# A change to a kernel

A Trainium2 kernel in raw Bass. Each change is traced through the code before it is run; then its result is given, and at the end why.

## The inputs

From the reference program:

~~~python
kernel_name = 'mk_xattn_ffn_d4_seqx_r4_b090d6'
~~~

The reference program's inputs, by name, type and shape:

~~~text
x: float32 [2, 1024, 256]
ctx_1024: float32 [2, 77, 256]
fside_Bx16xSxS2_0: float32 [2, 16, 1024, 77]
mask_Bx1xS2_ik0: int32 [2, 1, 77]
mask_Bx1xSxS2_bf0: bool [2, 1, 1024, 77]
L0_xattn_Wq: float32 [1024, 256]
L0_xattn_bq: float32 [1024]
L0_xattn_Wk: float32 [1024, 256]
L0_xattn_bk: float32 [1024]
L0_xattn_Wv: float32 [1024, 256]
L0_xattn_bv: float32 [1024]
L0_xattn_Wo: float32 [256, 1024]
L0_xattn_bo: float32 [256]
L0_ffn_W_in: float32 [256, 1024]
L0_ffn_b_in: float32 [1024]
L0_ffn_W_out: float32 [1024, 256]
L0_ffn_b_out: float32 [256]
L1_xattn_Wq: float32 [256, 256]
L1_xattn_Wk: float32 [256, 256]
L1_xattn_Wv: float32 [256, 256]
L1_xattn_Wo: float32 [256, 256]
L1_xattn_W1: float32 [1024, 256]
L1_xattn_b1: float32 [1024]
L1_xattn_W2: float32 [256, 1024]
L1_xattn_b2: float32 [256]
L1_xattn_g1: float32 [256]
L1_xattn_be1: float32 [256]
L1_xattn_g2: float32 [256]
L1_xattn_be2: float32 [256]
L1_ffn_ln1_g: float32 [256]
L1_ffn_ln1_b: float32 [256]
L1_ffn_w_qkv: float32 [256, 768]
L1_ffn_b_qkv: float32 [768]
L1_ffn_w_o: float32 [256, 256]
L1_ffn_b_o: float32 [256]
L1_ffn_ln2_g: float32 [256]
L1_ffn_ln2_b: float32 [256]
L1_ffn_gate_w: float32 [256, 8]
L1_ffn_gate_b: float32 [8]
L1_ffn_W1: float32 [8, 256, 1024]
L1_ffn_b1: float32 [8, 1024]
L1_ffn_W2: float32 [8, 1024, 256]
L1_ffn_b2: float32 [8, 256]
L2_ffn_Wg: float32 [256, 8]
L2_ffn_bg: float32 [8]
L2_ffn_W1: float32 [8, 256, 1024]
L2_ffn_b1: float32 [8, 1024]
L2_ffn_W2: float32 [8, 1024, 256]
L2_ffn_b2: float32 [8, 256]
L3_xattn_wq: float32 [256, 256]
L3_xattn_bq: float32 [256]
L3_xattn_wk: float32 [256, 256]
L3_xattn_bk: float32 [256]
L3_xattn_wv: float32 [256, 256]
L3_xattn_bv: float32 [256]
L3_xattn_wo: float32 [256, 256]
L3_xattn_bo: float32 [256]
L3_ffn_Wr: float32 [256, 8]
L3_ffn_br: float32 [8]
L3_ffn_W1: float32 [8, 256, 1024]
L3_ffn_W2: float32 [8, 1024, 256]
~~~

## The kernel

This version passes the check below. Parts that the changes do not touch are left out, as marked.

~~~python
from contextlib import ExitStack, nullcontext
import concourse.bass as bass
from concourse import mybir
ALU = mybir.AluOpType
ACT = mybir.ActivationFunctionType
F32 = mybir.dt.float32
BF16 = mybir.dt.bfloat16
I32 = mybir.dt.int32
U8 = mybir.dt.uint8
AX = mybir.AxisListType.X
P = 128
BATCH, SEQ, D = 2, 1024, 256
TOK = BATCH * SEQ
NT = TOK // P
KD = D // P
# ... lines 16 to 18 left out
HEADS, DK = 16, 16
FF = 1024
FB = FF // P
EXPERTS = 8
CH = 512
NCH = TOK // CH
ROW = D + EXPERTS
PLACES = (EXPERTS * NT + 2) * P
RING = 4
EPS = 1e-5
# ... lines 29 to 32 left out
class Core:
    def __init__(self, nc, ctx, dram):
        self.nc, self.dram = nc, dram
        sb = lambda name, shape, dt=F32: ctx.enter_context(nc.sbuf_tensor(name, shape, dt))
        self.x = sb("x_resid", [P, NT, D])
        self.rows = sb("x_norm", [P, NT, ROW])
        self.xn = self.rows[:, :, 0:D]
        self.xnT = sb("x_normT", [P, KD, TOK])
        self.ctxT = sb("ctxT_sb", [P, KD, BATCH * KEYS])
        self.ident = sb("ident", [P, P])
        self.ps = ctx.enter_context(nc.psum_tensor("banks", [P, 8, CH], F32))
# ... lines 44 to 47 left out
    def semaphore(self, ctx, name):
# ... lines 49 to 56 left out
def bcast(ap, n):
    return ap.unsqueeze(0).broadcast_to([n] + list(ap.shape))
def load_inputs(core):
    nc, dram = core.nc, core.dram
    core.inputs_in = core.lasting_semaphore("inputs_in")
# ... lines 62 to 64 left out
class Loads:
    def __init__(self, core, ctx, name):
        self.core, self.ctx, self.name = core, ctx, name
        self.arrived, self.total = core.lasting_semaphore(f"{name}_in"), 0
        self.at = {}
    def place(self, n, shape, dt=F32):
# ... lines 71 to 74 left out
    def load(self, n, shape, source, dt=F32):
        self.at[n] = self.ctx.enter_context(self.core.nc.sbuf_tensor(f"{self.name}_{n}", shape, dt))
        self.core.nc.sync.dma_start(self.at[n][:], source).then_inc(self.arrived, 16)
        self.total += 16
    def wait(self, eng):
        eng.wait_ge(self.arrived, self.total)
    def __getitem__(self, n):
        return self.at[n]
def load_affine(core, ctx, name, gain, shift):
    loads = Loads(core, ctx, name)
    loads.load("gain", [P, KD], gain)
    loads.load("shift", [P, KD], shift)
    return loads
def layer_norm(core, name, src, dst, dstT=None, affineT=None, gain=None, shift=None, first=False, fetch=None):
    nc = core.nc
    with ExitStack() as ctx:
        sb = lambda n, shape, dt=F32: ctx.enter_context(nc.sbuf_tensor(f"{name}_{n}", shape, dt))
        sem = lambda n: core.semaphore(ctx, f"{name}_{n}")
        stats, moments = sb("stats", [P, NT, 6]), sb("moments", [P, NT, 2])
        std, rstd = sb("std", [P, NT]), sb("rstd", [P, NT])
        stats_done, moments_done, std_done, rstd_done = sem("stats"), sem("moments"), sem("std"), sem("rstd")
# ... lines 96 to 100 left out
            g_bc, s_bc = sb("gain", [P, D]), sb("shift", [P, D])
        block = core.stage(ctx)
        @block.sync
        def _(sp):
            if fetch is not None:
                fetch(sp)
            if gain is not None:
                sp.dma_start(g_bc[:], bcast(gain, P)).then_inc(gains_in, 16)
                sp.dma_start(s_bc[:], bcast(shift, P)).then_inc(gains_in, 16)
                sp.wait_ge(gains_in, 32)
# ... lines 111 to 147 left out
        def _(act):
            act.wait_ge(moments_done, NT + 1)
            act.activation(std[:], moments[:, :, 1], ACT.Sqrt).then_inc(std_done, 1)
            if dstT is not None:
                if affineT is not None:
                    affineT.wait(act)
                for g in range(NCH):
                    act.wait_ge(transposed, 2 * g + 1)
                    evacuate(act, True, g, 0).then_inc(evacuated, 1)
        if dstT is not None:
            @block.tensor
            def _(pe):
                for g in range(NCH):
                    pe.wait_ge(tile_normed, 4 * g + 4)
                    for k in range(KD):
                        for j in range(4):
                            mm = pe.transpose(core.ps[:, 2 * g + k, j * P:(j + 1) * P],
                                              dst[:, 4 * g + j, k * P:(k + 1) * P], core.ident[:])
                        mm.then_inc(transposed, 1)
# ... lines 167 to 171 left out
        block = core.stage(ctx)
        @block.tensor
        def _(pe):
            for g in range(NCH):
                for k in range(KD):
                    for j in range(4):
                        mm = pe.transpose(core.ps[:, 2 * g + k, j * P:(j + 1) * P],
                                          src[:, 4 * g + j, k * P:(k + 1) * P], core.ident[:])
                    mm.then_inc(transposed, 1)
        @block.vector
        def _(dve):
            for g in range(NCH):
                dve.wait_ge(transposed, 2 * g + 2)
                dve.tensor_copy(dstT[:, 1, g * CH:(g + 1) * CH], core.ps[:, 2 * g + 1, :]).then_inc(evacuated, 1)
        @block.scalar
        def _(act):
            for g in range(NCH):
                act.wait_ge(transposed, 2 * g + 1)
                act.copy(dstT[:, 0, g * CH:(g + 1) * CH], core.ps[:, 2 * g, :]).then_inc(evacuated, 1)
class QueryAttentionWeights:
    def __init__(self, core, ctx):
        self.dram = core.dram
# ... lines 194 to 203 left out
        dram = self.dram
# ... lines 205 to 214 left out
        self.dram = core.dram
        sb = lambda n, shape, dt=F32: ctx.enter_context(core.nc.sbuf_tensor(f"qw_{n}", shape, dt))
        self.loads = Loads(core, ctx, "q")
# ... lines 218 to 223 left out
        self.amax, self.scale, self.inv = sb("amax", [P, 2 * FB]), sb("scale", [P, 2 * FB]), sb("inv", [P, 2 * FB])
    def fetch(self, sp):
        dram = self.dram
# ... lines 227 to 230 left out
def query_softmax_attention(core, w, quant):
    nc, dram, ps = core.nc, core.dram, core.ps
    W = BATCH * KEYS
    SCALE = 64 ** -0.5
    with ExitStack() as ctx:
        sb = lambda n, shape, dt=F32: ctx.enter_context(nc.sbuf_tensor(f"a0_{n}", shape, dt))
        sem = lambda n: core.semaphore(ctx, f"a0_{n}")
# ... lines 238 to 247 left out
        s_mm, chain, bias_ready, exp_done, v_ready, y_mm, y_sb = (
            sem("s_mm"), sem("chain"), sem("bias"), sem("exp"), sem("v"), sem("y_mm"), sem("y_sb"))
        w_in_whole, wT_mm, wT_sb = sem("w_in_whole"), sem("wT_mm"), sem("wT_sb")
        block = core.stage(ctx)
# ... lines 252 to 325 left out
        def _(dve):
# ... lines 327 to 331 left out
            def weight_scales(i, wt):
                half = slice(i * FB, (i + 1) * FB)
# ... lines 334 to 372 left out
def quantised_ffn(core, quant):
    nc, dram, ps = core.nc, core.dram, core.ps
    x, xn, xnT = core.x, core.xn, core.xnT
    with ExitStack() as ctx:
        sb = lambda n, shape, dt=F32: ctx.enter_context(nc.sbuf_tensor(f"q_{n}", shape, dt))
        sem = lambda n: core.semaphore(ctx, f"q_{n}")
        stats, moments = sb("stats", [P, NT, 6]), sb("moments", [P, NT, 2])
        std, rstd = sb("std", [P, NT]), sb("rstd", [P, NT])
# ... lines 381 to 383 left out
        shifted = sb("shifted", [P, 2, KD, CH])
        x_high, x_low = sb("x_high", [P, KD, TOK], BF16), sb("x_low", [P, KD, TOK], BF16)
        hid = sb("hid", [P, FB, TOK])
        hmaxes, hmax = sb("hmaxes", [P, FB * NCH]), sb("hmax", [P, 1])
        stats_done, moments_done, std_done, rstd_done, tile_normed = sem("stats"), sem("moments"), sem("std"), sem("rstd"), sem("normed")
        chain, xT_mm, xT_sb, xmax_done, xred, scales_done, xq_done = (
            sem("chain"), sem("xT_mm"), sem("xT_sb"), sem("xmax"), sem("xred"), sem("scales"), sem("xq"))
        h_mm, h_sb, hred, hmax_done, hq_done, bias_done, y_mm, y_sb = (
            sem("h_mm"), sem("h_sb"), sem("hred"), sem("hmax"), sem("hq"), sem("bias"), sem("y_mm"), sem("y_sb"))
        block = core.stage(ctx)
        @block.gpsimd
        def _(pool):
            pool.wait_ge(xmax_done, NCH + 1)
            pool.partition_all_reduce(xs[:, 0:1], xmax[:, 0:1], P, bass.bass_isa.ReduceOp.max).then_inc(xred, 1)
            pool.wait_ge(tile_normed, NT)
            pool.tensor_tensor(x[:], x[:], quant.b_out[:].unsqueeze(1).broadcast_to([P, NT, D]), ALU.add).then_inc(bias_done, 1)
            pool.wait_ge(hmax_done, FB * NCH + 1)
            pool.partition_all_reduce(hs[:, 0:1], hmax[:, 0:1], P, bass.bass_isa.ReduceOp.max).then_inc(hred, 1)
# ... lines 402 to 497 left out
        def _(act):
            act.wait_ge(moments_done, NT + 1)
            act.activation(std[:], moments[:, :, 1], ACT.Sqrt).then_inc(std_done, 1)
            for g in range(NCH):
                for k in range(KD):
                    act.wait_ge(xT_mm, KD * g + k + 1)
                    act.copy(xnT[:, k, g * CH:(g + 1) * CH], ps[:, 2 * g + k, :]).then_inc(xT_sb, 1)
            act.wait_ge(scales_done, 1)
            for n in range(FB * NCH):
                c, f = n // FB, n % FB
                act.wait_ge(h_mm, n + 1)
                act.activation(hid[:, f, c * CH:(c + 1) * CH], ps[:, n % 4, :], ACT.Gelu, bias=quant.b_in[:, f:f + 1],
                               scale=worth[:, f:f + 1]).then_inc(h_sb, 1)
def load_headed_cross_attention(core, ctx, name, wqT, wkT, wvT, woT, mask=None, bq=None, bk=None, bv=None):
    loads = Loads(core, ctx, name)
# ... lines 513 to 523 left out
def headed_cross_attention(core, name, w, out, bias=None):
    nc, dram, ps = core.nc, core.dram, core.ps
    W = BATCH * KEYS
    HW = 4 * KEYS
    QUADS, QROWS = 4, 2 * DK
    with ExitStack() as ctx:
        sb = lambda n, shape, dt=F32: ctx.enter_context(nc.sbuf_tensor(f"{name}_{n}", shape, dt))
        sem = lambda n: core.semaphore(ctx, f"{name}_{n}")
# ... lines 532 to 556 left out
        s_mm, s_sb, chain, max_done, s_ready, exp_done, pT_mm, pT_sb, sums_done, rs_done, rT_mm, o_mm, oT_sb, y_mm, y_sb = (
            sem(x) for x in ("s_mm", "s_sb", "chain", "max", "s_ready", "exp", "pT_mm", "pT_sb", "sums", "rs", "rT_mm", "o_mm", "oT_sb", "y_mm", "y_sb"))
        block = core.stage(ctx)
        @block.sync
        def _(sp):
            w.wait(sp)
            if bias is not None:
                for t in range(NT):
                    if t >= 3:
                        sp.wait_ge(s_sb, t - 2)
                    sp.dma_start(bt[:, t % 3, :, :], bias[t]).then_inc(bias_in[t % 3], 16)
# ... lines 568 to 594 left out
        def _(dve):
# ... lines 596 to 600 left out
            w.wait(dve)
# ... lines 602 to 634 left out
            def scores(t):
# ... lines 636 to 644 left out
                else:
                    for k in range(KD):
                        half = s[:, i, 8 * k:8 * k + 8, :].rearrange("p (r h) n -> p r h n", r=QUADS)
# ... lines 648 to 660 left out
            def normalise(t):
                dve.wait_ge(o_mm, t + 1)
                dve.wait_ge(rT_sb, t + 1)
                if t >= 2:
                    dve.wait_ge(y_mm, t - 1)
                dve.tensor_tensor(oT[:, t % 2].rearrange("p k n -> p (k n)"), ps[:, 6, 0:KD * P], rsT[:, t % 2, :], ALU.mult).then_inc(oT_sb, 1)
            def add_projection(t):
                dve.wait_ge(y_mm, t + 1)
                dve.tensor_tensor(out[:, t, :], out[:, t, :], ps[:, 7, 0:D], ALU.add).then_inc(y_sb, 1)
# ... lines 670 to 686 left out
        def _(act):
            w.wait(act)
            for n in range(KD * NCH):
                act.wait_ge(q_mm, n + 1)
                out_, in_ = qT[:, n // NCH, (n % NCH) * CH:(n % NCH + 1) * CH], ps[:, 4 + n % 4, :]
                if projection_bias:
                    act.activation(out_, in_, ACT.Identity, bias=bqT[:, n // NCH:n // NCH + 1]).then_inc(q_sb, 1)
# ... lines 694 to 707 left out
            def widen_reciprocals(t):
# ... lines 709 to 711 left out
                act.copy(rs[:, t % 2], rs_one[:, t % 2, :].unsqueeze(2).broadcast_to([P, HEADS, DK])).then_inc(rs_wide, 1)
# ... lines 713 to 728 left out
        def _(pe):
            w.wait(pe)
# ... lines 731 to 751 left out
            pe.wait_ge(q_sb, KD * NCH)
# ... lines 753 to 763 left out
            def turn_reciprocals(t):
                pe.wait_ge(rs_wide, t + 1)
                if t:
                    pe.wait_ge(rT_sb, t)
                    pe.wait_ge(y_sb, t)
# ... lines 769 to 771 left out
            def project(t):
                pe.wait_ge(oT_sb, t + 1)
                if t:
                    pe.wait_ge(y_sb, t)
                for k in range(KD):
                    mm = pe.matmul(ps[:, 7, 0:D], oT[:, t % 2, k, :], w["wo"][:, k, :], start=(k == 0), stop=(k == KD - 1))
                mm.then_inc(y_mm, 1)
# ... lines 779 to 812 left out
def load_plain_cross_attention(core, ctx):
    loads = Loads(core, ctx, "a2")
# ... lines 815 to 817 left out
def plain_cross_attention(core, inputs):
    nc, dram, ps = core.nc, core.dram, core.ps
    with ExitStack() as ctx:
        sb = lambda n, shape, dt=F32: ctx.enter_context(nc.sbuf_tensor(f"a2_{n}", shape, dt))
        sem = lambda n: core.semaphore(ctx, f"a2_{n}")
# ... lines 823 to 827 left out
        s_mm, chain, s_ready, exp_done, rs_done, pT_mm, pT_sb, y_mm, y_sb = (
            sem(x) for x in ("s_mm", "chain", "s_ready", "exp", "rs", "pT_mm", "pT_sb", "y_mm", "y_sb"))
        block = core.stage(ctx)
        PER = 4
        @block.sync
        def _(sp):
            inputs.wait(sp)
        @block.tensor
        def _(pe):
            for t in range(NT):
                for k in range(KD):
                    mm = pe.matmul(ps[:, t // PER, (t % PER) * KEYS:(t % PER + 1) * KEYS], core.xnT[:, k, t * P:(t + 1) * P],
                                   core.ctxT[:, k, (t // 8) * KEYS:(t // 8 + 1) * KEYS], start=(k == 0), stop=(k == KD - 1))
                if t % PER == PER - 1:
                    mm.then_inc(s_mm, 1)
            inputs.wait(pe)
            pe.wait_ge(exp_done, NT)
            for g in range(NT // 4):
                for j in range(4):
                    mm = pe.transpose(ps[0:KEYS, 4 + g, j * P:(j + 1) * P], p[:, 4 * g + j, :], core.ident[:])
                mm.then_inc(pT_mm, 1)
            for t in range(NT):
                pe.wait_ge(pT_sb, t // 4 + 1)
                if t >= 4:
                    pe.wait_ge(y_sb, t - 3)
                pe.matmul(ps[:, t % 4, 0:D], pT[:, t, :], ctx_sb[:, t // 8, :], start=True, stop=True).then_inc(y_mm, 1)
        @block.scalar
        def _(act):
            for t in range(NT):
                act.wait_ge(s_ready, t // 8 + 1)
                act.activation(p[:, t, :], s[:, t, :], ACT.Exp, accum_out=sums[:, t:t + 1]).then_inc(exp_done, 1)
            for g in range(NT // 4):
                act.wait_ge(pT_mm, g + 1)
                act.copy(pT[:, 4 * g:4 * g + 4, :], ps[0:KEYS, 4 + g, :].rearrange("p (t n) -> p t n", n=P)).then_inc(pT_sb, 1)
        @block.vector
        def _(dve):
            count = [0]
            def link(ins):
                count[0] += 1
                ins.then_inc(chain, 1)
                dve.wait_ge(chain, count[0])
            inputs.wait(dve)
            link(dve.tensor_scalar(mf[:], mi[:], NEG, None, ALU.mult))
            for b in range(BATCH):
                dve.wait_ge(s_mm, 2 * b + 2)
                sb_ = s[:, 8 * b:8 * b + 8, :]
                for c in range(2):
                    link(dve.scalar_tensor_tensor(s[:, 8 * b + 4 * c:8 * b + 4 * c + 4, :],
                                                  ps[:, 2 * b + c, 0:PER * KEYS].rearrange("p (t k) -> p t k", k=KEYS),
                                                  D ** -0.5, mf[:, b, :].unsqueeze(1).broadcast_to([P, 4, KEYS]), ALU.mult, ALU.add))
                link(dve.tensor_reduce(mx[:, 8 * b:8 * b + 8], sb_, AX, ALU.max))
                dve.tensor_tensor(sb_, sb_, mx[:, 8 * b:8 * b + 8].unsqueeze(2).broadcast_to([P, 8, KEYS]), ALU.subtract).then_inc(s_ready, 1)
            dve.wait_ge(exp_done, NT)
            link(dve.reciprocal(rs[:], sums[:]))
            for t in range(NT):
# ... lines 883 to 942 stand in the diff
    table = dram["scratch_rows"][0:TOK + 1, :]
    joined = src is not x
    local = kind == "threshold"
    G = {"top2": 2, "threshold": EXPERTS, "top1": 1}[kind]
    S = min(G * NT + EXPERTS, EXPERTS * NT)
    W = NT if local else S
    COLS = G * W if local else W
    with ExitStack() as ctx:
        sb = lambda n, shape, dt=F32: ctx.enter_context(nc.sbuf_tensor(f"{name}_{n}", shape, dt))
        sem = lambda n: core.semaphore(ctx, f"{name}_{n}")
        w1_sb, w2_sb = sb("w1", [P, EXPERTS, KD, FF]), sb("w2", [P, EXPERTS, FB, D])
        b1_sb = sb("b1", [P, EXPERTS, FB]) if b1 is not None else None
        wg_sb, bg_sb, rank = sb("wg", [P, KD, EXPERTS]), sb("bg", [P, EXPERTS]), sb("rank", [P, EXPERTS])
        lane, counting = sb("lane", [P, 1]), sb("counting", [P, EXPERTS * NT + 2])
        if affine is not None:
            g_sb, s_sb = sb("gain", [P, KD]), sb("shift", [P, KD])
        stats, moments = sb("stats", [P, NT, 6]), sb("moments", [P, NT, 2])
        std, rstd = sb("std", [P, NT]), sb("rstd", [P, NT])
        ones_b, before_b, lanes_b = sb("ones_b", [P, P], BF16), sb("before_b", [P, P], BF16), sb("lanes_b", [P, P], BF16)
        tiles_b, back_b = sb("tiles_b", [P, W], BF16), sb("back_b", [P, NT], BF16)
        earlier, pad_row = sb("earlier", [P, EXPERTS, EXPERTS]), sb("pad_row", [1, ROW])
        if not local:
            m1, m2, r1, e2 = (sb(n, [P, NT]) for n in ("m1", "m2", "r1", "e2"))
# ... lines 966 to 973 left out
        weight, row_ids, bias = sb("weight", [P, RING]), sb("row_ids", [P, RING], I32), sb("bias", [P, 2, FB])
# ... lines 975 to 980 left out
        before = y[:, 0, 0:P]
# ... lines 982 to 986 left out
        lane_hits = xnT[:, 0, :].bitcast(BF16).rearrange("p (u t n) -> p u t n", u=2, t=NT)
        if b2 is not None:
# ... lines 989 to 994 left out
        w1_tile = xnT[:].rearrange("p u (k f) -> p u k f", k=KD)
        stats_done, moments_done, std_done, rstd_done, tile_normed = sem("stats"), sem("moments"), sem("std"), sem("rstd"), sem("normed")
        transposed, evac_act, evac_dve, added = sem("transposed"), sem("evac_act"), sem("evac_dve"), sem("added")
        params_in, stored, x_stored, pad_ready, made, x_in = (
            sem("params_in"), sem("stored"), sem("x_stored"), sem("pad_ready"), sem("made"), sem("x_in"))
        expert_in, experts_ready = [sem(f"expert_in{v}") for v in range(4)], sem("experts_ready")
        g_mm, chain, act_in, act_out, w_done, chosen_done, rank_mm = (
            sem("g_mm"), sem("chain"), sem("act_in"), sem("act_out"), sem("w"), sem("chosen"), sem("rank_mm"))
        b2_split, parts_done, lanes_done, table_mm, ids_done = (
            sem("b2_split"), sem("parts"), sem("lanes"), sem("table_mm"), sem("ids"))
        ids_in, ids_seen, tail_in, y_free, y_taken, acc_in = (
            sem("ids_in"), sem("ids_seen"), sem("tail"), sem("y_free"), sem("y_taken"), sem("acc_in"))
        rT_mm, rT_sb, h_mm, hT_sb, y_mm, y_sb, w1_in = (
            sem(n) for n in ("rT_mm", "rT_sb", "h_mm", "hT_sb", "y_mm", "y_sb", "w1_in"))
        y_out = core.lasting_semaphore(f"{name}_y_out")
        rows_in = [core.lasting_semaphore(f"{name}_rows_in{v}") for v in range(RING)]
        block = core.stage(ctx)
        R_BANK, H_BANK, Y_BANK, RANK_BANK, TABLE_BANK = (0, 7), (1, 3), (5, 6), 5, 6
# ... lines 1013 to 1034 left out
        def _(sp):
            for e in range(EXPERTS + 4):
                if e >= 4:
                    sp.wait_ge(expert_in[e % 4], e // 4 * 32)
                    sp.sem_inc(experts_ready, 1)
                if e < EXPERTS:
                    sp.dma_start(w1_sb[:, e, :, :], w1[e].rearrange("(k p) f -> p k f", p=P)).then_inc(expert_in[e % 4], 16)
                    sp.dma_start(w2_sb[:, e, :, :], w2[e].rearrange("(f p) d -> p f d", p=P)).then_inc(expert_in[e % 4], 16)
            sp.wait_ge(acc_in, 1)
            if not last:
                sp.dma_start(x[:], stream.rearrange("(t p) d -> p t d", p=P)).then_inc(x_in, 16)
                sp.wait_ge(x_in, 16)
        @block.gpsimd
        def _(pool):
# ... lines 1049 to 1053 left out
            pool.tensor_copy(ids[:, COLS:COLS + 3], pad_id[:].broadcast_to([P, 3])).then_inc(made, 1)
            pool.wait_ge(params_in, PARAMS)
            pool.tensor_copy(before_b[:], before).then_inc(made, 1)
# ... lines 1057 to 1060 left out
            if b2 is not None:
# ... lines 1062 to 1068 left out
                pool.tensor_tensor(b2_rest, b2_rest, b2_parts[:], ALU.subtract).then_inc(b2_split, 1)
# ... lines 1070 to 1072 left out
                pool.tensor_tensor(b2_rest[0:1], b2_rest[0:1], b2_parts[0:1], ALU.subtract).then_inc(b2_split, 1)
# ... lines 1074 to 1087 left out
            def add_rows(s, u, v, i, last_pair):
# ... lines 1089 to 1092 left out
                pool.wait_ge(y_sb, s + 3)
# ... lines 1094 to 1112 left out
        def _(pe):
# ... lines 1114 to 1160 left out
            def second(s, u, e):
                pe.wait_ge(hT_sb, s * 2 + 5)
                pe.wait_ge(y_sb, s + 1)
# ... lines 1164 to 1169 left out
                mm.then_inc(y_mm, 1)
# ... lines 1171 to 1195 left out
        def _(dve):
# ... lines 1197 to 1209 left out
            for t in range(NT):
                dve.bn_stats(stats[:, t, :], src[:, t, :]).then_inc(stats_done, 1)
            for t in range(NT):
                dve.wait_ge(stats_done, t + 1)
                dve.bn_aggr(moments[:, t, :], stats[:, t, :]).then_inc(moments_done, 1)
            dve.wait_ge(moments_done, NT)
            dve.tensor_scalar(moments[:, :, 1], moments[:, :, 1], EPS, None, ALU.add).then_inc(moments_done, 1)
            dve.wait_ge(std_done, 1)
            dve.reciprocal(rstd[:], std[:]).then_inc(rstd_done, 1)
# ... lines 1219 to 1221 left out
            for t in range(NT):
                dve.tensor_scalar(xn[:, t, :], src[:, t, :], moments[:, t, 0:1], rstd[:, t:t + 1], ALU.subtract, ALU.mult).then_inc(tile_normed, 1)
# ... lines 1224 to 1238 left out
            if kind == "top2":
# ... lines 1240 to 1243 left out
                dve.tensor_tensor(m2[:], m2[:], m1[:], ALU.subtract).then_inc(act_in, 1)
# ... lines 1245 to 1414 left out
def load_projections(core, ctx):
    loads = Loads(core, ctx, "sp")
# ... lines 1417 to 1420 left out
def self_attention(core, w, acc):
    nc, dram, ps = core.nc, core.dram, core.ps
    KT = SEQ // P
    NP = BATCH * HEADS // 2
    with ExitStack() as ctx:
        sb = lambda n, shape, dt=F32: ctx.enter_context(nc.sbuf_tensor(f"sa_{n}", shape, dt))
        sem = lambda n: core.semaphore(ctx, f"sa_{n}")
# ... lines 1428 to 1440 left out
                sem2("mm"), sem2("high"), sem2("rest"), sem2("middle"), sem2("split"), [sem2("stored0"), sem2("stored1")],
# ... lines 1442 to 1448 left out
            def _(sp):
                w.wait(sp)
                def store_steps(m):
                    j, b = 2 + m // 2, m % 2
                    sp.wait_ge(d_split, m + 1)
                    for i in range(PARTS):
                        sp.dma_start(parts_d[i, (j % 2) * P:(j % 2 + 1) * P, b * CH:(b + 1) * CH], part_d[i][:, m % 2, :]).then_inc(d_stored[m % 2], 16)
                for n in range(NQ):
                    j, c = n // NCH, n % NCH
                    sp.wait_ge(split, n + 1)
                    for i in range(PARTS):
                        sp.dma_start(parts[j // 2, i, (j % 2) * P:(j % 2 + 1) * P, c * CH:(c + 1) * CH], part[i][:, n % 2, :]).then_inc(stored[n % 2], 16)
                    if n >= K0 + 3 and n % 2:
                        store_steps((n - K0 - 3) // 2)
                store_steps(3)
                for u in range(2):
                    sp.wait_ge(stored[u], NQ // 2 * 48)
                    sp.wait_ge(d_stored[u], 2 * 48)
            @block.tensor
            def _(pe):
                w.wait(pe)
                for n in range(NQ):
                    j, c = n // NCH, n % NCH
                    if n >= 4:
                        pe.wait_ge(rest_done, n - 3)
                    if n >= K0 + 4:
                        pe.wait_ge(k_sb, n - K0 - 3)
                    for k in range(KD):
                        mm = pe.matmul(ps[:, n % 4, :], wqkv[:, k, j * P:(j + 1) * P], core.xnT[:, k, c * CH:(c + 1) * CH],
                                       start=(k == 0), stop=(k == KD - 1))
                    mm.then_inc(mm_done, 1)
                for t in range(NT):
                    if t >= 4:
                        pe.wait_ge(v_sb, t - 3)
                    for k in range(KD):
                        mm = pe.matmul(ps[:, 4 + t % 4, 0:D], core.xnT[:, k, t * P:(t + 1) * P], wqkv[:, k, 2 * D:3 * D],
                                       start=(k == 0), stop=(k == KD - 1))
                    mm.then_inc(v_mm, 1)
            @block.gpsimd
            def _(pool):
                pool.memset(vh[:, :, :, DK:DK + 1], 1.0).then_inc(ones, 1)
# ... lines 1490 to 1574 left out
        with ExitStack() as c3:
            sb3 = lambda n, shape, dt=F32: c3.enter_context(nc.sbuf_tensor(f"sh_{n}", shape, dt))
            sem3 = lambda n: core.semaphore(c3, f"sh_{n}")
            U = 4
# ... lines 1579 to 1655 left out
            def _(pool):
                for u in range(U):
                    pool.memset(ks[u][SR:SR + PARTS, :, :], 1.0).then_inc(ones_in, 1)
            def first_pass(pe, s, c):
                u, h, t, half = s % U, c // (2 * KT), c // 2 % KT, c % 2
# ... lines 1661 to 1670 left out
            def _(pe):
                pe.wait_ge(ones_in, U)
                def turn_maxima(s):
                    pe.wait_ge(m_split, s + 1)
                    bank_free(pe, ("m", s, 0))
                    pe.transpose(ps[0:2 * KT, bank["m", s, 0], 0:P], m32[:], core.ident[:]).then_inc(mT_mm, 1)
# ... lines 1677 to 1727 left out
            def _(act):
# ... lines 1729 to 1743 left out
                for s in range(NP):
                    for n in range(s * 2 * KT, (s + 1) * 2 * KT):
# ... lines 1746 to 1750 left out
                        act.activation(pT[:, n % 4, :, :], ps[:, B_BANK + 2 * (n % 2):B_BANK + 2 * (n % 2) + 2, :], ACT.Exp,
                                       scale=DK ** -0.5).then_inc(exp_done, 1)
# ... lines 1753 to 1757 left out
            def _(dve):
# ... lines 1759 to 1763 left out
                def reduce_scores(s, chunks):
                    for c in chunks:
                        n = s * NA + c
                        h, t, half = c // (2 * KT), c // 2 % KT, c % 2
                        col = h * KT + t
                        if c // 2 not in RISING[s]:
                            dve.wait_ge(a_mm, n + 1)
                            dve.tensor_reduce(mhalf[:, s % 2, half, col:col + 1], ps[:, bank["a", s, c], :], AX, ALU.max).then_inc(a_max, 1)
# ... lines 1772 to 1779 left out
                def maxima_rows(s):
# ... lines 1781 to 1787 left out
                    dve.tensor_tensor(mT[:, 2, :], mrest[:], mT[:, 1, :], ALU.subtract).then_inc(mT_sb, 1)
# ... lines 1789 to 1822 left out
def token_projection(core, name, w, b, acc):
    nc, ps = core.nc, core.ps
    with ExitStack() as ctx:
        w_sb = ctx.enter_context(nc.sbuf_tensor(f"{name}_w", [P, KD, D], F32))
        b_sb = ctx.enter_context(nc.sbuf_tensor(f"{name}_b", [P, D], F32))
        loaded, bias_done, y_mm, y_sb = (core.semaphore(ctx, f"{name}_{n}") for n in ("loaded", "bias", "y_mm", "y_sb"))
        block = core.stage(ctx)
        @block.sync
        def _(sp):
            sp.dma_start(w_sb[:], w.rearrange("(k p) d -> p k d", p=P)).then_inc(loaded, 16)
            sp.dma_start(b_sb[:], bcast(b, P)).then_inc(loaded, 16)
            sp.wait_ge(loaded, 32)
        @block.tensor
        def _(pe):
            pe.wait_ge(loaded, 32)
            for t in range(NT):
                if t >= 4:
                    pe.wait_ge(y_sb, t - 3)
                for k in range(KD):
                    mm = pe.matmul(ps[:, t % 4, 0:D], core.xnT[:, k, t * P:(t + 1) * P], w_sb[:, k, :], start=(k == 0), stop=(k == KD - 1))
                mm.then_inc(y_mm, 1)
        @block.vector
        def _(dve):
            dve.wait_ge(loaded, 32)
            dve.tensor_tensor(acc[:], acc[:], b_sb[:].unsqueeze(1).broadcast_to([P, NT, D]), ALU.add).then_inc(bias_done, 1)
            dve.wait_ge(bias_done, 1)
            for t in range(NT):
                dve.wait_ge(y_mm, t + 1)
                dve.tensor_tensor(acc[:, t, :], acc[:, t, :], ps[:, t % 4, 0:D], ALU.add).then_inc(y_sb, 1)
def add_to(core, name, dst, src, row=None):
    nc = core.nc
    with ExitStack() as ctx:
        done = core.semaphore(ctx, f"{name}_done")
        if row is not None:
            row_sb = ctx.enter_context(nc.sbuf_tensor(f"{name}_row", [P, D], F32))
            src = row_sb[:].unsqueeze(1).broadcast_to([P, NT, D])
        loaded = core.semaphore(ctx, f"{name}_loaded")
        block = core.stage(ctx)
        @block.sync
        def _(sp):
            if row is not None:
                sp.dma_start(row_sb[:], bcast(row, P)).then_inc(loaded, 16)
                sp.wait_ge(loaded, 16)
        @block.vector
        def _(dve):
            if row is not None:
                dve.wait_ge(loaded, 16)
            dve.tensor_tensor(dst[:], dst[:], src if row is not None else src[:], ALU.add).then_inc(done, 1)
def store_output(core):
    nc = core.nc
    with ExitStack() as ctx:
        stored = core.semaphore(ctx, "out_stored")
        block = core.stage(ctx)
        @block.sync
        def _(sp):
            sp.dma_start(core.dram["out"].rearrange("b (t p) d -> p (b t) d", p=P), core.x[:]).then_inc(stored, 16)
            sp.wait_ge(stored, 16)
def program(nc, dram, stages=range(1, 9)):
    with ExitStack() as ctx:
        core = Core(nc, ctx, dram)
        x, xn, xnT = core.x, core.xn, core.xnT
        load_inputs(core)
        if 1 in stages:
            with ExitStack() as layer:
                quant = QuantisedWeights(core, layer)
                with ExitStack() as attention:
                    weights = QueryAttentionWeights(core, attention)
                    def fetch_layer(sp):
                        weights.fetch(sp)
                        quant.fetch(sp)
                    layer_norm(core, "n0", x, xn, xnT, first=True, fetch=fetch_layer)
                    query_softmax_attention(core, weights, quant)
                quantised_ffn(core, quant)
        if 3 in stages:
            with ExitStack() as layer:
# ... lines 1898 to 1919 stand in the diff
        if 5 in stages:
            with ExitStack() as layer:
                inputs = load_plain_cross_attention(core, layer)
                layer_norm(core, "n8", x, xn, xnT)
                plain_cross_attention(core, inputs)
        if 6 in stages:
            routed_layer(core, "m2", "threshold", x, dram["scratch_acc"], ACT.Relu, dram["L2_Wg"], dram["L2_bg"],
                         dram["L2_W1"], dram["L2_b1"], dram["L2_W2"], dram["L2_b2"])
        if 7 in stages:
            with ExitStack() as layer:
                inputs = load_headed_cross_attention(core, layer, "a3", *(dram[f"L3_w{n}"] for n in "qkvo"), mask=dram["mask_bf"],
                                                     bq=dram["L3_bq"], bk=dram["L3_bk"], bv=dram["L3_bv"])
                layer_norm(core, "n10", x, xn, xnT)
                add_to(core, "bo3", x, None, row=dram["L3_bo"])
                headed_cross_attention(core, "a3", inputs, x)
        if 8 in stages:
            routed_layer(core, "m3", "top1", x, dram["out"].rearrange("b s d -> (b s) d"), ACT.Gelu, dram["L3_Wr"], dram["L3_br"],
                         dram["L3_W1"], None, dram["L3_W2"], last=True)
        else:
            store_output(core)
def laid_out(inputs):
    import numpy as np
    g = lambda n: np.asarray(inputs[n])
    t = lambda n: np.ascontiguousarray(np.swapaxes(np.asarray(inputs[n]), -1, -2))
# ... lines 1944 to 1947 left out
    a["bias"] = np.ascontiguousarray(g("fside_Bx16xSxS2_0").reshape(BATCH, HEADS, SEQ // P, P, KEYS).transpose(0, 2, 3, 1, 4)
# ... lines 1949 to 1960 left out
    a["L1_W1T"], a["L1_W2T"] = t("L1_xattn_W1"), t("L1_xattn_W2")
    a["L1_b1"] = g("L1_xattn_b1")
    for n in ("b2", "g1", "be1", "g2", "be2"):
        a[f"L1_{n}"] = g(f"L1_xattn_{n}")
    for n in ("ln1_g", "ln1_b", "ln2_g", "ln2_b", "gate_w", "gate_b", "W1", "b1", "W2", "b2"):
        a[f"L1f_{n}"] = g(f"L1_ffn_{n}")
    a["L1f_wqkv"], a["L1f_bqkv"], a["L1f_wo"], a["L1f_bo"] = (g(f"L1_ffn_{n}") for n in ("w_qkv", "b_qkv", "w_o", "b_o"))
    for n in ("Wg", "bg", "W1", "b1", "W2", "b2"):
# ... lines 1969 to 2004 left out
    dram = {n: nc.dram_tensor(n, a.shape, _mybir.dt.from_np(a.dtype), kind="ExternalInput").ap() for n, a in arrays.items()}
# ... lines 2006 to 2010 left out
~~~

## The check

Each version is built for the chip and then run in the instruction-level simulator with its race detector on. The run must end, and the outputs must be finite and agree with the reference within bounds. A version can fail by a data race, a semaphore race, a deadlock, NaN or inf, wrong values, a read of memory that it has not written, or a refusal by the build. The simulator fills memory that was never written with NaN and refuses most reads of bytes that still belong to an earlier tile.

## Change 1, to the kernel above

~~~diff
--- before.py
+++ after.py
@@ -883,60 +883,225 @@
                 dve.wait_ge(y_mm, t + 1)
                 dve.scalar_tensor_tensor(core.x[:, t, :], ps[:, t % 4, 0:D], rs[:, t:t + 1], core.x[:, t, :],
                                          ALU.mult, ALU.add).then_inc(y_sb, 1)
-def load_feed_forward(core, ctx, name, w1, b1, w2):
+def load_feed_forward(core, ctx, name, w1, b1, w2, b2, gain, shift):
     loads = Loads(core, ctx, name)
     loads.load("w1", [P, KD, FF], w1.rearrange("(k p) f -> p k f", p=P))
     loads.load("b1", [P, FB], b1)
     loads.load("w2", [P, FB, D], w2.rearrange("(f p) d -> p f d", p=P))
+    loads.load("b2", [P, D], bcast(b2, P))
+    loads.load("gain", [P, D], bcast(gain, P))
+    loads.load("shift", [P, D], bcast(shift, P))
     return loads
-def feed_forward(core, name, w, func, acc):
+def feed_forward_between_norms(core, name, w, before, after, func):
     nc, ps = core.nc, core.ps
+    x, xn, xnT = core.x, core.xn, core.xnT
     with ExitStack() as ctx:
+        sb = lambda n, shape, dt=F32: ctx.enter_context(nc.sbuf_tensor(f"{name}_{n}", shape, dt))
         sem = lambda n: core.semaphore(ctx, f"{name}_{n}")
-        hid = ctx.enter_context(nc.sbuf_tensor(f"{name}_hid", [P, 2, FB, CH], F32))
+        hid = sb("hid", [P, 2, FB, CH])
+        entry = sb("entry", [P, NT, D])
+        centred, leaving = sb("centred", [P, 2, D]), sb("leaving", [P, 4, D])
+        stats, moments, rstd = sb("stats", [P, NT, 6]), sb("moments", [P, NT, 2]), sb("rstd", [P, NT])
+        stats2, moments2, rstd2 = sb("stats2", [P, NT, 6]), sb("moments2", [P, NT, 2]), sb("rstd2", [P, NT])
+        stats3, moments3, rstd3 = sb("stats3", [P, NT, 6]), sb("moments3", [P, NT, 2]), sb("rstd3", [P, NT])
         h_mm, h_sb, y_mm, y_sb = sem("h_mm"), sem("h_sb"), sem("y_mm"), sem("y_sb")
-        HB, YB = 4, 4
+        entry_stats, entry_moments, entry_rstd, entered = sem("entry_stats"), sem("entry_moments"), sem("entry_rstd"), sem("entered")
+        entry_mm, entry_act, entry_dve = sem("entry_mm"), sem("entry_act"), sem("entry_dve")
+        shifted, biased = sem("shifted"), sem("biased")
+        out_stats, out_moments, out_rstd, centred_done, x_done = sem("out_stats"), sem("out_moments"), sem("out_rstd"), sem("centred"), sem("x")
+        x_stats, x_moments, x_rstd, x_normed = sem("x_stats"), sem("x_moments"), sem("x_rstd"), sem("x_normed")
+        n_stats, n_moments, n_rstd, left = sem("n_stats"), sem("n_moments"), sem("n_rstd"), sem("left")
+        left_mm, left_act, left_dve = sem("left_mm"), sem("left_act"), sem("left_dve")
+        half, half_set, entry_eps, out_eps, x_eps, n_eps = sb("half", [P, 1]), sem("half"), sem("entry_eps"), sem("out_eps"), sem("x_eps"), sem("n_eps")
+        HB, Y_BANK, T_BANK, YB = 4, 4, 6, 4
         block = core.stage(ctx)
         @block.tensor
         def _(pe):
-            w.wait(pe)
+            def enter(g):
+                pe.wait_ge(entered, 4 * g + 4)
+                if g >= 2:
+                    pe.wait_ge(entry_act, g - 1)
+                    pe.wait_ge(entry_dve, g - 1)
+                for k in range(KD):
+                    for j in range(4):
+                        mm = pe.transpose(ps[:, Y_BANK + 2 * (g % 2) + k, j * P:(j + 1) * P], entry[:, 4 * g + j, k * P:(k + 1) * P], core.ident[:])
+                    mm.then_inc(entry_mm, 1)
             def first(c):
+                pe.wait_ge(entry_act, c + 1)
+                pe.wait_ge(entry_dve, c + 1)
                 for f in range(FB):
                     n = c * FB + f
                     if n >= HB:
                         pe.wait_ge(h_sb, n - HB + 1)
                     for k in range(KD):
                         mm = pe.matmul(ps[:, f % HB, :], w["w1"][:, k, f * P:(f + 1) * P],
-                                       core.xnT[:, k, c * CH:(c + 1) * CH], start=(k == 0), stop=(k == KD - 1))
+                                       xnT[:, k, c * CH:(c + 1) * CH], start=(k == 0), stop=(k == KD - 1))
                     mm.then_inc(h_mm, 1)
             def second(c):
                 pe.wait_ge(h_sb, (c + 1) * FB)
                 for j in range(YB):
-                    if c:
-                        pe.wait_ge(y_sb, (c - 1) * YB + j + 1)
+                    t = c * YB + j
+                    if t >= 2:
+                        pe.wait_ge(y_sb, t - 1)
                     for f in range(FB):
-                        mm = pe.matmul(ps[:, HB + j, 0:D], hid[:, c % 2, f, j * P:(j + 1) * P], w["w2"][:, f, :],
+                        mm = pe.matmul(ps[:, Y_BANK + t % 2, 0:D], hid[:, c % 2, f, j * P:(j + 1) * P], w["w2"][:, f, :],
                                        start=(f == 0), stop=(f == FB - 1))
                     mm.then_inc(y_mm, 1)
+                    if t >= 4:
+                        leave(t - 4)
+            def leave(t):
+                pe.wait_ge(left, t + 1)
+                if t:
+                    pe.wait_ge(left_act, t)
+                    pe.wait_ge(left_dve, t)
+                for k in range(KD):
+                    mm = pe.transpose(ps[:, T_BANK + k, 0:P], leaving[:, t % 4, k * P:(k + 1) * P], core.ident[:])
+                mm.then_inc(left_mm, 1)
+            enter(0)
+            enter(1)
+            w.wait(pe)
             first(0)
+            enter(2)
+            enter(3)
             for c in range(NCH):
                 if c + 1 < NCH:
                     first(c + 1)
+                if c == 0:
+                    pe.wait_ge(entry_act, NCH)
+                    pe.wait_ge(entry_dve, NCH)
                 second(c)
+            for t in range(NT - 4, NT):
+                leave(t)
         @block.scalar
         def _(act):
+            before.wait(act)
             w.wait(act)
-            for c in range(NCH):
+            after.wait(act)
+            def entry_turned(g):
+                act.wait_ge(entry_mm, 2 * g + 1)
+                act.activation(xnT[:, 0, g * CH:(g + 1) * CH], ps[:, Y_BANK + 2 * (g % 2), :], ACT.Identity, bias=before["shift"][:, 0:1],
+                               scale=before["gain"][:, 0:1]).then_inc(entry_act, 1)
+            def hidden(c):
                 if c >= 2:
                     act.wait_ge(y_mm, (c - 1) * YB)
                 for f in range(FB):
                     act.wait_ge(h_mm, c * FB + f + 1)
                     act.activation(hid[:, c % 2, f, :], ps[:, f % HB, :], func, bias=w["b1"][:, f:f + 1]).then_inc(h_sb, 1)
+            def left_turned(t):
+                act.wait_ge(left_mm, t + 1)
+                act.activation(xnT[:, 0, t * P:(t + 1) * P], ps[:, T_BANK, 0:P], ACT.Identity, bias=after["shift"][:, 0:1],
+                               scale=after["gain"][:, 0:1]).then_inc(left_act, 1)
+            entry_turned(0)
+            entry_turned(1)
+            hidden(0)
+            entry_turned(2)
+            entry_turned(3)
+            for c in range(NCH):
+                if c + 1 < NCH:
+                    hidden(c + 1)
+                for t in range(4 * c - 4, 4 * c):
+                    if t >= 0:
+                        left_turned(t)
+            for t in range(NT - 4, NT):
+                left_turned(t)
+        @block.gpsimd
+        def _(pool):
+            w.wait(pool)
+            pool.memset(half[:], -0.5).then_inc(half_set, 1)
+            pool.wait_ge(half_set, 1)
+            pool.wait_ge(entry_moments, NT)
+            pool.tensor_scalar(rstd[:], moments[:, :, 1], EPS, None, ALU.add).then_inc(entry_eps, 1)
+            pool.wait_ge(entry_eps, 1)
+            pool.tensor_tensor(rstd[:], rstd[:], half[:].broadcast_to([P, NT]), ALU.pow).then_inc(entry_rstd, 1)
+            pool.wait_ge(entered, NT)
+            pool.tensor_tensor(xn, xn, w["b2"][:].unsqueeze(1).broadcast_to([P, NT, D]), ALU.add).then_inc(biased, 1)
+            pool.tensor_tensor(x[:], x[:], w["shift"][:].unsqueeze(1).broadcast_to([P, NT, D]), ALU.add).then_inc(shifted, 1)
+            def inverse_deviation(u, spread, inverse, ready, eps_added, done):
+                pool.wait_ge(ready, u + 1)
+                pool.tensor_scalar(inverse[:, u:u + 1], spread[:, u, 1:2], EPS, None, ALU.add).then_inc(eps_added, 1)
+                pool.wait_ge(eps_added, u + 1)
+                pool.tensor_tensor(inverse[:, u:u + 1], inverse[:, u:u + 1], half[:], ALU.pow).then_inc(done, 1)
+            for t in range(NT + 2):
+                if t < NT:
+                    inverse_deviation(t, moments, rstd, out_moments, out_eps, out_rstd)
+                if 1 <= t < NT + 1:
+                    inverse_deviation(t - 1, moments2, rstd2, x_moments, x_eps, x_rstd)
+                if 2 <= t:
+                    inverse_deviation(t - 2, moments3, rstd3, n_moments, n_eps, n_rstd)
         @block.vector
         def _(dve):
-            for t in range(NT):
-                dve.wait_ge(y_mm, t + 1)
-                dve.tensor_tensor(acc[:, t, :], acc[:, t, :], ps[:, HB + t % YB, 0:D], ALU.add).then_inc(y_sb, 1)
+            before.wait(dve)
+            w.wait(dve)
+            after.wait(dve)
+            for t in range(NT):
+                dve.bn_stats(stats[:, t, :], xn[:, t, :]).then_inc(entry_stats, 1)
+            for t in range(NT):
+                dve.wait_ge(entry_stats, t + 1)
+                dve.bn_aggr(moments[:, t, :], stats[:, t, :]).then_inc(entry_moments, 1)
+            dve.wait_ge(entry_rstd, 1)
+            def entry_turned(g):
+                dve.wait_ge(entry_mm, 2 * g + 2)
+                dve.tensor_scalar(xnT[:, 1, g * CH:(g + 1) * CH], ps[:, Y_BANK + 2 * (g % 2) + 1, :], before["gain"][:, 1:2],
+                                  before["shift"][:, 1:2], ALU.mult, ALU.add).then_inc(entry_dve, 1)
+            for g in range(NCH):
+                for t in range(4 * g, 4 * g + 4):
+                    dve.tensor_scalar(entry[:, t, :], xn[:, t, :], moments[:, t, 0:1], rstd[:, t:t + 1],
+                                      ALU.subtract, ALU.mult).then_inc(entered, 1)
+                if g:
+                    entry_turned(g - 1)
+            entry_turned(NCH - 1)
+            dve.wait_ge(biased, 1)
+            dve.wait_ge(shifted, 1)
+            dve.wait_ge(entered, NT)
+            for t in range(NT + 5):
+                a, b, c, d, e = t, t - 1, t - 2, t - 3, t - 5
+                has = lambda u: 0 <= u < NT
+                if has(e):
+                    dve.wait_ge(left_mm, e + 1)
+                    dve.tensor_scalar(xnT[:, 1, e * P:(e + 1) * P], ps[:, T_BANK + 1, 0:P], after["gain"][:, 1:2],
+                                      after["shift"][:, 1:2], ALU.mult, ALU.add).then_inc(left_dve, 1)
+                if has(a):
+                    dve.wait_ge(y_mm, a + 1)
+                    dve.tensor_tensor(xn[:, a, :], xn[:, a, :], ps[:, Y_BANK + a % 2, 0:D], ALU.add).then_inc(y_sb, 1)
+                if has(b):
+                    dve.wait_ge(out_moments, b + 1)
+                    if b >= 2:
+                        dve.wait_ge(x_done, b - 1)
+                    dve.scalar_tensor_tensor(centred[:, b % 2, :], xn[:, b, :], moments[:, b, 0:1], w["gain"][:],
+                                             ALU.subtract, ALU.mult).then_inc(centred_done, 1)
+                if has(c):
+                    dve.wait_ge(x_rstd, c + 1)
+                    dve.tensor_scalar(xn[:, c, :], x[:, c, :], moments2[:, c, 0:1], rstd2[:, c:c + 1],
+                                      ALU.subtract, ALU.mult).then_inc(x_normed, 1)
+                if has(a):
+                    dve.wait_ge(y_sb, a + 1)
+                    dve.bn_stats(stats[:, a, :], xn[:, a, :]).then_inc(out_stats, 1)
+                if has(b):
+                    dve.wait_ge(out_rstd, b + 1)
+                    dve.wait_ge(centred_done, b + 1)
+                    dve.scalar_tensor_tensor(x[:, b, :], centred[:, b % 2, :], rstd[:, b:b + 1], x[:, b, :],
+                                             ALU.mult, ALU.add).then_inc(x_done, 1)
+                if has(c):
+                    dve.wait_ge(x_normed, c + 1)
+                    dve.bn_stats(stats3[:, c, :], xn[:, c, :]).then_inc(n_stats, 1)
+                if has(a):
+                    dve.wait_ge(out_stats, a + 1)
+                    dve.bn_aggr(moments[:, a, :], stats[:, a, :]).then_inc(out_moments, 1)
+                if has(b):
+                    dve.wait_ge(x_done, b + 1)
+                    dve.bn_stats(stats2[:, b, :], x[:, b, :]).then_inc(x_stats, 1)
+                if has(c):
+                    dve.wait_ge(n_stats, c + 1)
+                    dve.bn_aggr(moments3[:, c, :], stats3[:, c, :]).then_inc(n_moments, 1)
+                if has(b):
+                    dve.wait_ge(x_stats, b + 1)
+                    dve.bn_aggr(moments2[:, b, :], stats2[:, b, :]).then_inc(x_moments, 1)
+                if has(d):
+                    dve.wait_ge(n_rstd, d + 1)
+                    if d >= 4:
+                        dve.wait_ge(left_mm, d - 3)
+                    dve.tensor_scalar(leaving[:, d % 4, :], xn[:, d, :], moments3[:, d, 0:1], rstd3[:, d:d + 1],
+                                      ALU.subtract, ALU.mult).then_inc(left, 1)
 def routed_layer(core, name, kind, src, stream, func, gate_w, gate_b, w1, b1, w2, b2=None, affine=None, last=False):
     nc, dram, ps = core.nc, core.dram, core.ps
     x, xn, xnT = core.x, core.xn, core.xnT
@@ -1898,22 +2063,15 @@
                 inputs = load_headed_cross_attention(core, layer, "a1", *(dram[f"L1_W{n}T"] for n in "qkvo"))
                 layer_norm(core, "n2", x, xn, xnT)
                 headed_cross_attention(core, "a1", inputs, xn, bias=dram["bias"])
-            with ExitStack() as layer:
-                affineT = load_affine(core, layer, "a3n", dram["L1_g1"], dram["L1_be1"])
-                inputs = load_feed_forward(core, layer, "f1", dram["L1_W1T"], dram["L1_b1"], dram["L1_W2T"])
-                with nc.sbuf_tensor("l1_h", [P, NT, D], F32) as h:
-                    layer_norm(core, "n3", xn, h, xnT, affineT=affineT)
-                add_to(core, "b2", xn, None, row=dram["L1_b2"])
-                feed_forward(core, "f1", inputs, ACT.Gelu, xn)
-            layer_norm(core, "n4", xn, xn, gain=dram["L1_g2"], shift=dram["L1_be2"])
-            add_to(core, "r1", x, xn)
         if 4 in stages:
             with ExitStack() as layer:
-                affineT = load_affine(core, layer, "a6n", dram["L1f_ln1_g"], dram["L1f_ln1_b"])
+                affine6 = load_affine(core, layer, "a6n", dram["L1f_ln1_g"], dram["L1f_ln1_b"])
                 projections = load_projections(core, layer)
-                layer_norm(core, "n5", x, xn)
-                with nc.sbuf_tensor("l1f_h", [P, NT, D], F32) as h:
-                    layer_norm(core, "n6", xn, h, xnT, affineT=affineT)
+                with ExitStack() as inner:
+                    affine3 = load_affine(core, inner, "a3n", dram["L1_g1"], dram["L1_be1"])
+                    inputs = load_feed_forward(core, inner, "f1", dram["L1_W1T"], dram["L1_b1"], dram["L1_W2T"], dram["L1_b2"],
+                                               dram["L1_g2"], dram["L1_be2"])
+                    feed_forward_between_norms(core, "f1", inputs, affine3, affine6, ACT.Gelu)
                 self_attention(core, projections, xn)
             routed_layer(core, "m1", "top2", xn, dram["scratch_acc"], ACT.Relu, dram["L1f_gate_w"], dram["L1f_gate_b"],
                          dram["L1f_W1"], dram["L1f_b1"], dram["L1f_W2"], dram["L1f_b2"], affine=(dram["L1f_ln2_g"], dram["L1f_ln2_b"]))
~~~

### Trace

1. Hunks in order.
 - `load_feed_forward` gains `b2`, `gain`, `shift`, each [P, D] by `bcast`, on `f1_in`.
 - `feed_forward_between_norms` replaces `feed_forward`. It adds `entry`, `centred` (2 slots), `leaving` (4 slots), three sets of stats/moments/rstd, `half`, and about 30 semaphores. Banks are 0-3 hidden, 4-7 entry transposes, then 4-5 y and 6-7 leaving transposes.
 - PE gets `enter`, `first`, `second`, `leave`. ACT gets `entry_turned`, `hidden`, `left_turned`. Pool computes rstd by `ALU.pow`. DVE runs a skewed loop of NT + 5 trips.
 - The program drops n3, b2, n4, r1, n5, n6 and calls the fused stage in stage 4.

2. Arithmetic against the removed calls. n3 was LN(xn) into xnT with affine; `entry` plus `entry_turned` gives that. b2 goes into `xn` on Pool and the FFN is added from PSUM. n4 and r1 were x += LN(xn)*g2 + be2. Now `x` gets `shift` on Pool, `centred` = (xn - mean)*gain, then centred*rstd + x. n5 left LN(x) in `xn`; trip c writes that. n6 is `leaving`, turned with `after`. All six pieces are present.

3. Space, per partition: x 16, rows 16.5, xnT 16, hid 32, entry 16, w1 8, w2 8, three rows 3, centred and leaving 6, small tensors about 2 KiB, plus projections and constants. That is roughly 135 to 140 KiB, far below 208.

4. Parameters: does each reader wait? ACT and DVE wait for `before`, `w`, `after`; Pool waits for `w`, and PE for `w` before `first(0)`. `enter(0)` and `enter(1)` need only `entry` and `ident`. Closed.

5. Entry on DVE. bn_stats is waited by `entry_stats` t + 1; Pool waits `entry_moments` 16, adds EPS, waits `entry_eps`, and raises to `half`, whose memset is waited through `half_set`. DVE waits `entry_rstd`, which also orders its own moments. EPS keeps the base positive, so -0.5 gives no NaN. The operands are SBUF, legal for Pool; the Trainium skill does not say whether `pow` runs there.

6. Entry banks. `enter(0)` fills 4, 5 and `enter(1)` fills 6, 7. `enter(2)` waits `entry_act` and `entry_dve` at 1, `enter(3)` at 2: the slot two back is drained. ACT waits `entry_mm` 2g + 1 and DVE 2g + 2. DVE issues group 1's entered tiles before `entry_turned(0)`, so `enter(1)` can proceed. `first(0)` needs both counts at 1. ACT does turned 0, 1, hidden 0, turned 2, 3; PE does enter 0, 1, first 0, enter 2, 3. No cycle.
 Before `second(0)`, PE waits both counts at 4, so banks 4-7 are empty when y and leave take them.

7. Does Pool overwrite `xn` or `x` too soon? `pool.wait_ge(entered, NT)` follows every DVE read of `xn`. DVE waits `biased` and `shifted` before its main loop. `moments` and `rstd` are reused: DVE waits `entered` NT first, and Pool's new rstd write waits `out_moments`, later still. `stats` was read by the entry bn_aggr, covered through `entry_rstd`.

8. Main DVE trip t = 6: e = 1, a = 6, b = 5, c = 4, d = 3.
 - y: PE's t = 6 matmul waited `y_sb` 5, so tile 4 had left bank 4. DVE adds, then bn_stats waits `y_sb` 7 and bn_aggr `out_stats` 7.
 - centred slot 1 for b = 5 waits `x_done` 4, tile 3 finished with it. The product waits `centred_done` 6 and `out_rstd` 6; bn_stats of x waits `x_done` 6, bn_aggr waits `x_stats` 6.
 - c = 4 writes `xn[:, 4]`. Its earlier readers were bn_stats in trip 4, completed by the `out_stats` wait, and centred in trip 5, completed by `centred_done` 5. `x_rstd` 5 comes after moments2.
 - d = 3 waits `n_rstd` 4, after moments3. At d = 4 it waits `left_mm` 1, so slot 0 is free.

9. Pool's order against DVE's. Pool trip u does out(u), x(u - 1), n(u - 2). DVE trip t needs x_rstd(t - 2), out_rstd(t - 1), n_rstd(t - 3), all in Pool trip t - 1. Their inputs, out_moments(t - 1), x_moments(t - 2), n_moments(t - 3), are all issued by DVE trip t - 1. At the end Pool trip 16 does x(15) and n(14), trip 17 does n(15), whose moments come in DVE trip 17. Totals are 16 each.

10. PE's leave against DVE. PE step t issues y(t), then leave(t - 4), waiting `left` t - 3, produced in DVE trip t - 1, and `left_dve` t - 4, produced first in trip t. Trip t needs only `left_mm` t - 4, from PE step t - 1. First case: leave(0) in step 4 needs trip 3, which needs y(3). Last: leave(15) needs `left` 16 from trip 18 and `left_dve` 15 from trip 19 (e = 14); trip 20 turns tile 15. No cycle and no shortage.

11. ACT's order: hidden(2), left 0-3, hidden(3), left 4-7, left 8-11, left 12-15. hidden(2) waits `y_mm` 4, reached in `second(0)` before any leave. hidden(3) waits `y_mm` 8, issued before leave(3). PE runs first(3) after second(1), by which time left 3 can drain. `hid[:, 1]` is overwritten only after second(1)'s last matmul. Progress holds.

12. Could `left_turned` overwrite an `xnT` chunk that `first` still reads? `left_turned(0)` waits `left_mm` 1, on a transpose issued after first(0), first(1), first(2). The TensorE page states matmuls complete in program order, so first(0) has read chunk 0. Tiles 12-15 follow first(3). Chunk 3 is untouched before then.

13. Banks 6 and 7: leave(t) waits both `left_act` t and `left_dve` t; `left_mm` is incremented only after the k = 1 transpose, so ACT and DVE read finished banks, each its own. No collision.

14. Lifetimes: `affine3` and f1 weights live in `inner`, closed after the stage whose readers awaited the DMAs; affine6 and projections live in `layer`. Tensor names do not repeat. `core.stage` and the semaphore reuse are in omitted lines, unchanged by the diff.

15. Forecast: no fault found. The riskiest new access is the overwriting of `xn[:, c, :]` while tile c's older readers could run, closed by `dve.wait_ge(centred_done, b + 1)` one trip earlier. The leftover uncertainty is Pool's `pow` and its precision.

Verdict before the run: it passes the check (chance of passing: 85 in 100).

### Result

The version passed the check. It also gave the right result on a Trainium2 chip.

## Why change 1 passed

A near version failed with a data race:

~~~text
PsumBankConflict: PSUM bank conflict (core 0): DVE READ(banks) and the earlier Activation READ(banks) both use PSUM bank 6, partitions 0-31, and nothing orders them: the earlier instruction is Activation instruction #222 and engine DVE is only synchronized with Activation instructions through #217.
Prior Instruction I-3414 : ACT Activation wait:S[f1_left_mm]>=1 out=[dt.float32@x_normT_set:[[4096, 128], [1, 128]]] in=[dt.float32@banks_set+3072:[[4096, 128], [1, 128]], dt.float32@a6n_shift_set:[[2, 128], [1, 1]], dt.float32@a6n_gain_set:[[2, 128], [1, 1]], 0] func=ActivationFunctionType.Identity  update:S[f1_left_act]++1
[cut]
~~~

From that version to this one:

~~~diff
--- before.py
+++ after.py
@@ -952,9 +952,9 @@
             def leave(t):
                 pe.wait_ge(left, t + 1)
-                if t >= 2:
-                    pe.wait_ge(left_act, t - 1)
-                    pe.wait_ge(left_dve, t - 1)
+                if t:
+                    pe.wait_ge(left_act, t)
+                    pe.wait_ge(left_dve, t)
                 for k in range(KD):
-                    mm = pe.transpose(ps[:, T_BANK + t % 2, k * P:(k + 1) * P], leaving[:, t % 4, k * P:(k + 1) * P], core.ident[:])
+                    mm = pe.transpose(ps[:, T_BANK + k, 0:P], leaving[:, t % 4, k * P:(k + 1) * P], core.ident[:])
                 mm.then_inc(left_mm, 1)
             enter(0)
@@ -990,5 +990,5 @@
             def left_turned(t):
                 act.wait_ge(left_mm, t + 1)
-                act.activation(xnT[:, 0, t * P:(t + 1) * P], ps[:, T_BANK + t % 2, 0:P], ACT.Identity, bias=after["shift"][:, 0:1],
+                act.activation(xnT[:, 0, t * P:(t + 1) * P], ps[:, T_BANK, 0:P], ACT.Identity, bias=after["shift"][:, 0:1],
                                scale=after["gain"][:, 0:1]).then_inc(left_act, 1)
             entry_turned(0)
@@ -1057,4 +1057,8 @@
                 a, b, c, d, e = t, t - 1, t - 2, t - 3, t - 5
                 has = lambda u: 0 <= u < NT
+                if has(e):
+                    dve.wait_ge(left_mm, e + 1)
+                    dve.tensor_scalar(xnT[:, 1, e * P:(e + 1) * P], ps[:, T_BANK + 1, 0:P], after["gain"][:, 1:2],
+                                      after["shift"][:, 1:2], ALU.mult, ALU.add).then_inc(left_dve, 1)
                 if has(a):
                     dve.wait_ge(y_mm, a + 1)
@@ -1099,8 +1103,4 @@
                     dve.tensor_scalar(leaving[:, d % 4, :], xn[:, d, :], moments3[:, d, 0:1], rstd3[:, d:d + 1],
                                       ALU.subtract, ALU.mult).then_inc(left, 1)
-                if has(e):
-                    dve.wait_ge(left_mm, e + 1)
-                    dve.tensor_scalar(xnT[:, 1, e * P:(e + 1) * P], ps[:, T_BANK + e % 2, P:2 * P], after["gain"][:, 1:2],
-                                      after["shift"][:, 1:2], ALU.mult, ALU.add).then_inc(left_dve, 1)
 def routed_layer(core, name, kind, src, stream, func, gate_w, gate_b, w1, b1, w2, b2=None, affine=None, last=False):
     nc, dram, ps = core.nc, core.dram, core.ps
~~~

The easiest place to break is the hand-off of each `leaving` tile. ACT evacuates one half and DVE the other, both released by the same `left_mm` count, with no wait between them. Here `ps[:, T_BANK + k, 0:P]` puts half 0 in bank 6, read by ACT, and half 1 in bank 7, read by DVE, so the two reads need no order.

The near version put both halves in bank `T_BANK + t % 2`, at columns 0:P and P:2P. Its message names bank 6 and two reads. The ACT instruction waits `f1_left_mm` >= 1 and reads at 3072 = 6 * 512, so it is `left_turned(0)`. Its partner is likely the DVE read with `e` = 0, since the DVE line is cut.

The deciding rule is in the message and on the Trainium skill's PSUM page: two engines on one bank and quadrant must be ordered, reads against reads and disjoint columns included.

Each half now has a single bank for all tiles, so `leave(t)` waits `left_act` and `left_dve` at t, not t - 1. That keeps TensorE from writing tile t while tile t - 1 is being read. The near version's alternating banks allowed t - 1. Whether moving the DVE read to the front of the trip matters for correctness was not run.

The trace in hindsight. The forecast was right. Step 13 decided it: `left_mm` rises only after the k = 1 transpose, ACT and DVE read "each its own" bank, and both counts at t guard reuse.



Step 15 ranked the overwriting of `xn[:, c, :]` as riskiest, while the near failure lay in the banks of step 13. The doubt left in steps 5 and 15 about Pool's `pow` is settled by the build, the simulator and the right result on the chip. Step 14 rests partly on the omitted lines of `core.stage` and the semaphore reuse.

To carry over. When a change splits the evacuation of one transposed tile between ACT and DVE on a shared semaphore, check that each engine's half lies in its own PSUM bank, and that the wait before the next write matches the number of slots left.
